# A change to a kernel

A Trainium2 kernel in Tile for eight cores. Each change is traced through the code before it is run; then its result is given, and at the end why.

## The inputs

From the reference program:

~~~python
kernel_name = 'mk_prb_d1_jaxref_r4_f7141c'
~~~

The reference program's inputs, by name, type and shape, before any split over the cores:

~~~text
L0_attn_input_tensor: bfloat16 [8, 512, 256]
L0_attn_ln_gamma: bfloat16 [256]
L0_attn_ln_beta: bfloat16 [256]
L0_attn_W_in: bfloat16 [256, 1160]
L0_attn_b_in: bfloat16 [1160]
L0_attn_A_log: bfloat16 [8]
L0_attn_D_skip: bfloat16 [8]
L0_attn_dt_bias: bfloat16 [8]
L0_attn_W_out: bfloat16 [512, 256]
L0_attn_b_out: bfloat16 [256]
L0_ffn_Wq: bfloat16 [256, 256]
L0_ffn_bq: bfloat16 [256]
L0_ffn_Wk: bfloat16 [256, 256]
L0_ffn_bk: bfloat16 [256]
L0_ffn_Wv: bfloat16 [256, 256]
L0_ffn_bv: bfloat16 [256]
L0_ffn_Wo: bfloat16 [256, 256]
L0_ffn_bo: bfloat16 [256]
L0_ffn_router_w: bfloat16 [256, 1]
L0_ffn_router_b: bfloat16 [1]
L0_ffn_W1: bfloat16 [4, 256, 1024]
L0_ffn_b1: bfloat16 [4, 1024]
L0_ffn_W2: bfloat16 [4, 1024, 256]
L0_ffn_b2: bfloat16 [4, 256]
L0_ffn_ln1_g: bfloat16 [256]
L0_ffn_ln1_b: bfloat16 [256]
L0_ffn_ln2_g: bfloat16 [256]
L0_ffn_ln2_b: bfloat16 [256]
~~~

## The kernel

This version passes the check below. Parts that the changes do not touch are left out, as marked.

~~~python
from concourse import bass, mybir
from concourse.bass import MemoryType
from concourse.libnrt import PhysicalAddress, physical_to_logical_core_id
from concourse.replica_groups import get_dma_mask_from_physical
BF = mybir.dt.bfloat16
F32 = mybir.dt.float32
F16 = mybir.dt.float16
I32 = mybir.dt.int32
ACT = mybir.ActivationFunctionType
OP = mybir.AluOpType
AX = mybir.AxisListType
EPS = 1e-5
def input_shard_spec():
    return {"L0_attn_input_tensor": (("core_a", "core_b", "hbm"), None, None)}
def bc(ap, dim, n):
    s = list(ap.shape)
    return ap.unsqueeze(dim).broadcast_to(s[:dim] + [n] + s[dim:])
def to_rank0(arm):
    rank = arm.logical % 8
    chip = arm.pa.phys - arm.pa.phys % 8
    (dst,) = [c for c in range(chip, chip + 8) if physical_to_logical_core_id(c, arm.node_id_4) == arm.logical - rank]
    pa = PhysicalAddress.from_phys(dst, node_id=arm.node_id_4)
    return rank, pa, (0xFFFF if rank == 0 else get_dma_mask_from_physical(arm.pa.phys, dst))
def kernel(tc, ins, outs):
    nc = tc.nc
    V, S, T, G = nc.vector, nc.scalar, nc.tensor, nc.gpsimd
    A = {k[8:]: v for k, v in ins.items() if k.startswith("L0_attn_")}
    F = {k[7:]: v for k, v in ins.items() if k.startswith("L0_ffn_")}
# ... lines 29 to 32 left out
    with es:
        cst = es.enter_context(tc.tile_pool(name="cst", bufs=1))
        sm = es.enter_context(tc.tile_pool(name="sm", bufs=2))
        hp = es.enter_context(tc.tile_pool(name="hp", bufs=2))
        es_m = contextlib.ExitStack()
        es_a = contextlib.ExitStack()
        pha = es_a.enter_context(tc.tile_pool(name="pha", bufs=1))
        wk = es_a.enter_context(tc.tile_pool(name="wk", bufs=2))
        def ct(shape, dt, name):
            return cst.tile(shape, dt, name=name, tag=name)
        def at(shape, dt, name):
            return pha.tile(shape, dt, name=name, tag=name)
        one_bf = ct([128, 128], BF, "one_bf")
        V.memset(one_bf[:], 1.0)
        ident = ct([128, 128], BF, "ident")
        G.affine_select(out=ident[:], in_=one_bf[:], pattern=[[-1, 128]], compare_op=OP.is_equal, fill=0.0, base=0, channel_multiplier=1)
        hm = ct([128, 8], F32, "hm")
        V.memset(hm[:], 1.0)
        G.affine_select(out=hm[:], in_=hm[:], pattern=[[-16, 8]], compare_op=OP.is_ge, fill=0.0, base=0, channel_multiplier=1)
        G.affine_select(out=hm[:], in_=hm[:], pattern=[[16, 8]], compare_op=OP.is_ge, fill=0.0, base=15, channel_multiplier=-1)
        hmx = ct([128, 2], F32, "hmx")
        V.tensor_reduce(out=hmx[:], in_=hm[:].rearrange("p (i j) -> p j i", j=2), axis=AX.X, op=OP.add)
        nhalf = ct([128, 8], F32, "nhalf")
        V.memset(nhalf[:], -0.5)
        x_sb = ct([128, 4, 256], BF, "x_sb")
        def load_w(name, src, eng, kd, n):
            t = (at if name in ("win", "wq", "wkk", "wv", "wout") else ct)([128, kd, n], BF, name)
            eng.dma_start(out=t[:], in_=src.rearrange("(k p) n -> p k n", p=128))
            return t
        vr = ct([16, 128], BF, "vr")
        def row(r, src, n):
            nc.sync.dma_start(out=vr[r:r + n, :], in_=src.rearrange("(r c) -> r c", c=128))
        def bcast(name, src, n):
            t = ct([128, n], BF, name)
            nc.sync.dma_start(out=t[:], in_=bc(src, 0, 128))
            return t
        for tb in range(4):
            (nc.sync if tb % 2 == 0 else nc.scalar).dma_start(out=x_sb[:, tb, :], in_=x_in[0, tb * 128:(tb + 1) * 128, :])
        wq = load_w("wq", F["Wq"][:, :], nc.scalar, 2, 256)
        wkk = load_w("wkk", F["Wk"][:, :], nc.scalar, 2, 256)
        row(0, A["ln_gamma"][:], 2)
        row(2, A["ln_beta"][:], 2)
        row(6, F["bq"][:], 2)
        row(8, F["bk"][:], 2)
        row(10, F["bv"][:], 2)
        row(4, A["b_in"][1024:1152], 1)
        nc.sync.dma_start(out=vr[5:6, 0:64], in_=A["b_in"][1088:1152].unsqueeze(0))
        nc.sync.dma_start(out=vr[5:6, 64:128], in_=A["b_in"][1024:1088].unsqueeze(0))
        win = at([128, 2, 1160], BF, "win")
        nc.sync.dma_start(out=win[:, :, 1024:1160], in_=A["W_in"][:, 1024:1160].rearrange("(k p) n -> p k n", p=128))
        dtb_b = bcast("dtb_b", A["dt_bias"][:], 8)
        binc_b = bcast("binc_b", A["b_in"][1024:1160], 136)
        alog_b = bcast("alog_b", A["A_log"][:], 8)
        vr2 = ct([32, 128], BF, "vr2")
        wv = load_w("wv", F["Wv"][:, :], nc.sync, 2, 256)
        nc.sync.dma_start(out=win[:, :, 512:1024], in_=A["W_in"][:, 512:1024].rearrange("(k p) n -> p k n", p=128))
        dsk_b = bcast("dsk_b", A["D_skip"][:], 8)
        bin_b = bcast("bin_b", A["b_in"][512:1024], 512)
        brow = ct([128, 1024], BF, "brow")
        G.memset(brow[:], 0.0)
        nc.sync.dma_start(out=brow[0:1, 0:512], in_=A["b_in"][0:512].unsqueeze(0))
# ... lines 94 to 98 left out
        nc.sync.dma_start(out=brow[1:2, 768:1024], in_=F["ln2_b"][:].unsqueeze(0))
        g1_b = bcast("g1_b", F["ln1_g"][:], 256)
        b1l_b = bcast("b1l_b", F["ln1_b"][:], 256)
        g2_b = bcast("g2_b", F["ln2_g"][:], 256)
        rw_b = bcast("rw_b", F["router_w"].rearrange("a b -> (a b)"), 256)
        nc.sync.dma_start(out=vr2[:], in_=F["b1"].rearrange("e (r c) -> (e r) c", c=128))
# ... lines 105 to 117 left out
        G.affine_select(out=row0[:], in_=one_bf[:], pattern=[[0, 128]], compare_op=OP.is_ge, fill=0.0, base=0, channel_multiplier=-1)
        row1 = ct([128, 128], BF, "row1")
        G.affine_select(out=row1[:], in_=one_bf[:], pattern=[[0, 128]], compare_op=OP.is_ge, fill=0.0, base=1, channel_multiplier=-1)
        tri_bf = ct([128, 128], BF, "tri_bf")
        G.affine_select(out=tri_bf[:], in_=one_bf[:], pattern=[[1, 128]], compare_op=OP.is_ge, fill=0.0, base=0, channel_multiplier=-1)
        tri_h = ct([128, 128], F16, "tri_h")
        G.affine_select(out=tri_h[:], in_=one_h[:], pattern=[[1, 128]], compare_op=OP.is_ge, fill=0.0, base=0, channel_multiplier=-1)
        u_h = ct([128, 128], F16, "u_h")
        G.affine_select(out=u_h[:], in_=one_h[:], pattern=[[-1, 128]], compare_op=OP.is_gt, fill=0.0, base=0, channel_multiplier=1)
        def ln_stats(src, name, n):
            st = ct([128, n, 6], F32, name + "st")
            mv = ct([128, n, 2], F32, name + "mv")
            for i in range(n):
                V.bn_stats(out=st[:, i, :], in_=src(i))
            for i in range(n):
                V.bn_aggr(out=mv[:, i, :], in_=st[:, i, :])
            return mv
        psA = es_a.enter_context(tc.tile_pool(name="psA", bufs=4, space=MemoryType.PSUM))
        psS = es_a.enter_context(tc.tile_pool(name="psS", bufs=2, space=MemoryType.PSUM))
        def pA(dt=F32, n=512):
            return psA.tile([128, n], dt, name="pA", tag="pA")
        def warm(n):
            wm = pA()
            for i in range(n):
                T.matmul(wm[:, 0:128], lhsT=one_bf[:], rhs=one_bf[:], start=True, stop=True)
# ... lines 143 to 146 left out
        V.tensor_scalar(out=ve[:, 0:4], in0=mv[:, :, 1], scalar1=EPS, scalar2=None, op0=OP.add)
        V.scalar_tensor_tensor(out=ve[:, 4:8], in0=ve[:, 0:4], scalar=EPS, in1=mv[:, :, 1], op0=OP.mult, op1=OP.add)
        S.activation(out=ve[:], in_=ve[:], func=ACT.Ln)
        S.activation(out=rs[:], in_=ve[:], func=ACT.Exp, scale=-0.5)
# ... lines 151 to 157 left out
        def do_nmb(i):
            V.tensor_scalar(out=nmb[:, i, :], in0=x_sb[:, i, :], scalar1=mv[:, i, 0:1], scalar2=rs[:, 4 + i:5 + i], op0=OP.subtract, op1=OP.mult)
# ... lines 160 to 162 left out
        for kd in range(2):
            pt = pA(BF, 1024)
            for tb in range(4):
                T.transpose(pt[:, tb * 128:(tb + 1) * 128], xnb[:, tb, kd * 128:(kd + 1) * 128], ident[:])
            if kd == 0:
                S.copy(out=xT[:, kd, :], in_=pt[:, 0:512])
            else:
                V.tensor_copy(out=xT[:, kd, :], in_=pt[:, 0:512])
        for i in range(1, 4):
            do_nmb(i)
        vc = ct([128, 16], F32, "vc")
        pt = pA(BF, 1024)
        T.transpose(pt[:, 0:12], vr[0:12, :], ident[0:12, 0:12])
        V.tensor_copy(out=vc[:, 0:12], in_=pt[:, 0:12])
        b1c = ct([128, 32], F32, "b1c")
        def do_b1c():
            pt = pA(BF, 1024)
            T.transpose(pt[:, 0:32], vr2[:], ident[0:32, 0:32])
            V.tensor_copy(out=b1c[:], in_=pt[:, 0:32])
        bq4 = ct([128, 2], F32, "bq4")
        V.tensor_scalar(out=bq4[:], in0=vc[:, 6:8], scalar1=0.25, scalar2=None, op0=OP.mult)
        qT = at([128, 2, 512], BF, "qT")
        kz = at([128, 2, 2, 512], BF, "kz")
        bkm = ct([128, 2, 2], F32, "bkm")
        for j in range(2):
            V.tensor_scalar(out=bkm[:, j, :], in0=vc[:, 8:10], scalar1=hmx[:, j:j + 1], scalar2=None, op0=OP.mult)
        vaug = at([128, 4, 16, 17], BF, "vaug")
        G.memset(vaug[:, :, :, 16:17], 1.0)
        def proj_fm(w, m):
            p = pA()
            for kd in range(2):
                T.matmul(p[:], lhsT=w[:, kd, m * 128:(m + 1) * 128], rhs=xT[:, kd, :], start=(kd == 0), stop=(kd == 1))
            return p
        def do_q(m):
            p = proj_fm(wq, m)
            def post():
                S.activation(out=qT[:, m, :], in_=p[:], func=ACT.Identity, bias=bq4[:, m:m + 1], scale=0.25)
            act_q.append(post)
        def do_k(m):
            p = proj_fm(wkk, m)
            def mask(j):
                V.tensor_scalar(out=kz[:, j, m, :], in0=p[:], scalar1=hmx[:, j:j + 1], scalar2=bkm[:, j, m:m + 1], op0=OP.mult, op1=OP.add)
            mask(0)
            return lambda: mask(1)
        def do_v(kb):
            p = pA()
            for kd in range(2):
                T.matmul(p[:, 0:256], lhsT=xT[:, kd, kb * 128:(kb + 1) * 128], rhs=wv[:, kd, :], start=(kd == 0), stop=(kd == 1))
            src = p[:, 0:256].rearrange("p (h d) -> p h d", d=16)
            V.tensor_copy(out=vaug[:, kb, :, 0:16], in_=src)
        def do_uT():
            for kd in range(2):
                pt = pA(BF, 1024)
                for tb in range(4):
                    T.transpose(pt[:, tb * 128:(tb + 1) * 128], nmb[:, tb, kd * 128:(kd + 1) * 128], ident[:])
                if kd == 0:
                    V.tensor_scalar(out=uT[:, kd, :], in0=pt[:, 0:512], scalar1=vc[:, kd:kd + 1], scalar2=vc[:, 2 + kd:3 + kd], op0=OP.mult, op1=OP.add)
                else:
                    S.activation(out=uT[:, kd, :], in_=pt[:, 0:512], func=ACT.Identity, scale=vc[:, kd:kd + 1], bias=vc[:, 2 + kd:3 + kd])
        for i in range(4):
            G.tensor_scalar(out=xn[:, i, :], in0=x_sb[:, i, :], scalar1=mv[:, i, 0:1], scalar2=rs[:, i:i + 1], op0=OP.subtract, op1=OP.mult)
# ... lines 224 to 228 left out
        G.tensor_tensor(out=dI[:], in0=bc(ident[:], 1, 8), in1=bc(dsk_b[:], 2, 128), op=OP.mult)
# ... lines 230 to 236 left out
        def do_dt():
            V.tensor_tensor(out=dbias[:], in0=binc_b[:, 128:136], in1=dtb_b[:], op=OP.add)
            for tb in range(4):
                p = pA()
                for kd in range(2):
                    T.matmul(p[:, 0:136], lhsT=uT[:, kd, tb * 128:(tb + 1) * 128], rhs=win[:, kd, 1024:1160], start=(kd == 0), stop=(kd == 1))
                V.tensor_tensor(out=dtp[:, tb, :], in0=p[:, 128:136], in1=dbias[:], op=OP.add)
                V.tensor_tensor(out=btm[:, tb, 0:64], in0=p[:, 0:64], in1=binc_b[:, 0:64], op=OP.add)
            V.scalar_tensor_tensor(out=dab[:], in0=dtf, scalar=-1.0, in1=dtf, op0=OP.mult, op1=OP.min)
            S.activation(out=dab[:], in_=dab[:], func=ACT.Exp)
            S.activation(out=dab[:], in_=dab[:], func=ACT.Ln, bias=1.0)
        def do_dt2():
            V.scalar_tensor_tensor(out=dtv[:].rearrange("p a b -> p (a b)"), in0=dtf, scalar=0.0, in1=dab[:], op0=OP.max, op1=OP.add)
            V.tensor_tensor(out=dtt[:], in0=dtv[:], in1=bc(aneg[:], 1, 4), op=OP.mult)
            V.tensor_scalar(out=dta[:], in0=dtt[:], scalar1=-1.0, scalar2=-60000.0, op0=OP.mult, op1=OP.max)
        def do_dec():
            pd = pA()
            dflat = dta[:].rearrange("p a b -> p (a b)")
            T.matmul(pd[:, 0:32], lhsT=tri_h[:], rhs=dflat, start=True, stop=True)
            T.matmul(pd[:, 32:64], lhsT=u_h[:], rhs=dflat, start=True, stop=True)
            T.matmul(pd[:, 64:96], lhsT=one_h[:], rhs=dflat, start=True, stop=True)
            S.preload_act_table_set("exp_and_others")
            S.activation(out=dec[:].rearrange("p a b c -> p (a b c)"), in_=pd[:, 0:96], func=ACT.Exp)
        attn = ct([128, 4, 256], BF, "attn")
        aT = ct([128, 2, 512], BF, "aT")
        x1 = ct([128, 4, 256], F32, "x1")
        x1T = ct([128, 2, 512], BF, "x1T")
        keys = ct([128, 4], F32, "keys")
        msk = ct([128, 4, 4], F32, "msk")
        l1 = ct([128, 4, 2], F32, "l1")
        rs1 = ct([128, 4], F32, "rs1")
        def ln1_t(tb, ps, on_act):
            pt = ps(BF, 1024)
            for kd in range(2):
                T.transpose(pt[:, kd * 128:(kd + 1) * 128], attn[:, tb, kd * 128:(kd + 1) * 128], ident[:])
            for kd in range(2):
                if on_act and kd:
                    S.activation(out=aT[:, kd, tb * 128:(tb + 1) * 128], in_=pt[:, kd * 128:(kd + 1) * 128], func=ACT.Identity, bias=vc[:, 10 + kd:11 + kd])
                else:
                    V.tensor_scalar(out=aT[:, kd, tb * 128:(tb + 1) * 128], in0=pt[:, kd * 128:(kd + 1) * 128], scalar1=vc[:, 10 + kd:11 + kd], scalar2=None, op0=OP.add)
        def ln1_w(tb, ps):
            p = ps()
            T.matmul(p[:, 0:256], lhsT=row0[:], rhs=brow[:, 512:768], start=True, stop=False)
            for kd in range(2):
                T.matmul(p[:, 0:256], lhsT=aT[:, kd, tb * 128:(tb + 1) * 128], rhs=wo[:, kd, :], start=False, stop=(kd == 1))
            V.tensor_tensor(out=x1[:, tb, :], in0=p[:, 0:256], in1=xn[:, tb, :], op=OP.add)
            st = sm.tile([128, 6], F32, name="st", tag="st")
            V.bn_stats(out=st[:], in_=x1[:, tb, :])
            V.bn_aggr(out=l1[:, tb, :], in_=st[:])
        def rstd(dst, mvs, n):
            v2 = sm.tile([128, 4], F32, name="v2", tag="v2")
            V.tensor_scalar(out=v2[:, 0:n], in0=mvs, scalar1=EPS, scalar2=None, op0=OP.add)
            G.tensor_tensor(out=dst, in0=v2[:, 0:n], in1=nhalf[:, 0:n], op=OP.pow)
        def ln1_n(tb, on_act):
            V.scalar_tensor_tensor(out=x1[:, tb, :], in0=x1[:, tb, :], scalar=l1[:, tb, 0:1], in1=g1_b[:], op0=OP.subtract, op1=OP.mult)
            V.scalar_tensor_tensor(out=x1[:, tb, :], in0=x1[:, tb, :], scalar=rs1[:, tb:tb + 1], in1=b1l_b[:], op0=OP.mult, op1=OP.add)
            x1b = sm.tile([128, 256], BF, name="x1b", tag="x1b")
            if on_act:
                S.copy(out=x1b[:], in_=x1[:, tb, :])
            else:
                G.tensor_copy(out=x1b[:], in_=x1[:, tb, :])
            return x1b
        def ln1_x(tb, ps, x1b, on_act):
            pt = ps(BF, 1024)
            for kd in range(2):
                T.transpose(pt[:, kd * 128:(kd + 1) * 128], x1b[:, kd * 128:(kd + 1) * 128], ident[:])
            dst = x1T[:, :, tb * 128:(tb + 1) * 128]
            src = pt[:, 0:256].rearrange("p (k t) -> p k t", k=2)
            if on_act:
                S.copy(out=dst, in_=src)
            else:
                V.tensor_copy(out=dst, in_=src)
            kj = sm.tile([128, 256], F32, name="kj", tag="kj")
            V.scalar_tensor_tensor(out=kj[:], in0=x1[:, tb, :], scalar=1.0, in1=rw_b[:], op0=OP.mult, op1=OP.mult, accum_out=keys[:, tb:tb + 1])
        def router(half):
            hs = slice(half * 2, half * 2 + 2)
            kk = sm.tile([128, 2], F32, name="kk", tag="kk")
            V.tensor_scalar(out=kk[:], in0=keys[:, hs], scalar1=rb_b[:, 0:1], scalar2=None, op0=OP.add)
            ki = sm.tile([128, 2], I32, name="ki", tag="ki")
            kf = sm.tile([128, 2], F32, name="kf", tag="kf")
            gt = sm.tile([128, 2], F32, name="gt", tag="gt")
            V.tensor_copy(out=ki[:], in_=kk[:])
            V.tensor_copy(out=kf[:], in_=ki[:])
            V.tensor_tensor(out=gt[:], in0=kf[:], in1=kk[:], op=OP.is_gt)
            V.tensor_tensor(out=ki[:], in0=kf[:], in1=gt[:], op=OP.subtract)
            V.tensor_scalar(out=ki[:], in0=ki[:], scalar1=3, scalar2=None, op0=OP.bitwise_and)
            V.tensor_copy(out=kf[:], in_=ki[:])
            for e in range(4):
                V.tensor_scalar(out=msk[:, e, hs], in0=kf[:], scalar1=float(e), scalar2=None, op0=OP.is_equal)
        act_q = []
        def flush(n=99):
            for _ in range(min(n, len(act_q))):
                act_q.pop(0)()
        wcb = at([128, 2, 128], BF, "wcb")
        G.tensor_copy(out=wcb[:, :, 0:64], in_=win[:, :, 1088:1152])
        G.tensor_copy(out=wcb[:, :, 64:128], in_=win[:, :, 1024:1088])
# ... lines 333 to 335 left out
        def do_bc():
            p = pA()
            for kd in range(2):
                T.matmul(p[:], lhsT=win[:, kd, 1024:1152], rhs=uT[:, kd, :], start=(kd == 0), stop=(kd == 1))
            V.tensor_scalar(out=bT[0:64, :], in0=p[0:64, :], scalar1=vc[0:64, 4:5], scalar2=None, op0=OP.add)
            p = pA()
            for kd in range(2):
                T.matmul(p[:], lhsT=wcb[:, kd, :], rhs=uT[:, kd, :], start=(kd == 0), stop=(kd == 1))
            V.tensor_scalar(out=cT[:], in0=p[:], scalar1=vc[:, 5:6], scalar2=None, op0=OP.add)
# ... lines 345 to 349 left out
        def hv(ap):
            return ap.rearrange("p (h d) -> p h d", d=64)
        def do_xs(tb):
            if tb == 0:
                V.tensor_tensor(out=ded[:], in0=dec[:, 1], in1=dtv[:], op=OP.mult)
            p = pA()
            for kd in range(2):
                T.matmul(p[:], lhsT=uT[:, kd, tb * 128:(tb + 1) * 128], rhs=win[:, kd, 512:1024], start=(kd == 0), stop=(kd == 1))
            V.tensor_tensor(out=xs[:, tb, :], in0=p[:], in1=bin_b[:], op=OP.add)
            G.tensor_tensor(out=hv(dtx[:, tb, :]), in0=hv(xs[:, tb, :]), in1=bc(dtv[:, tb, :], 2, 64), op=OP.mult)
            G.tensor_tensor(out=hv(dtxe[:, tb, :]), in0=hv(xs[:, tb, :]), in1=bc(ded[:, tb, :], 2, 64), op=OP.mult)
        def do_z(tb):
            p = pA()
            T.matmul(p[:], lhsT=row0[:], rhs=brow[:, 0:512], start=True, stop=False)
            for kd in range(2):
                T.matmul(p[:], lhsT=uT[:, kd, tb * 128:(tb + 1) * 128], rhs=win[:, kd, 0:512], start=False, stop=(kd == 1))
            def post():
                th = wk.tile([128, 512], BF, name="th", tag="th")
                S.activation(out=th[:], in_=p[:], func=ACT.Tanh, scale=0.5)
                V.scalar_tensor_tensor(out=sz[:, tb, :], in0=th[:], scalar=1.0, in1=p[:], op0=OP.add, op1=OP.mult)
            act_q.append(post)
        yT = at([128, 4, 512], BF, "yT")
        ss = {"bf": None, "f": None}
        drs = {}
        def do_dr(c):
            drs[c] = wk.tile([128, 8, 128], F16, name="dr", tag="dr")
            G.tensor_tensor(out=drs[c][:], in0=bc(tri_h[:], 1, 8), in1=bc(dta[:, c, :], 2, 128), op=OP.mult)
# ... lines 377 to 380 left out
        def do_gm(c):
            cs = slice(c * 128, (c + 1) * 128)
            pg = pA()
            T.matmul(pg[:, 0:128], lhsT=bT[:, cs], rhs=cT[:, cs], start=True, stop=True)
            gms[c] = wk.tile([128, 128], BF, name="gm", tag="gm")
            V.tensor_tensor(out=gms[c][:], in0=pg[:, 0:128], in1=tri_bf[:], op=OP.mult)
        def do_L(c, hh):
            if hh == 0:
                Ls[c] = wk.tile([128, 8, 128], BF, name="L", tag="L")
                Ms[c] = wk.tile([128, 8, 128], BF, name="M", tag="M")
            L, M = Ls[c], Ms[c]
            pl = pA()
            T.matmul(pl[:], lhsT=u_h[:], rhs=drs[c][:, hh * 4:hh * 4 + 4, :].rearrange("p a b -> p (a b)"), start=True, stop=True)
            def post():
                S.activation(out=L[:, hh * 4:hh * 4 + 4, :].rearrange("p a b -> p (a b)"), in_=pl[:], func=ACT.Exp)
                V.tensor_tensor(out=M[:, hh * 4:hh * 4 + 4, :], in0=L[:, hh * 4:hh * 4 + 4, :], in1=bc(gms[c][:], 1, 4), op=OP.mult)
            act_q.append(post)
        yis = {}
        def do_yi(c):
            pi = pA()
            T.matmul(pi[:], lhsT=cT[:, c * 128:(c + 1) * 128], rhs=ss["bf"][:], start=True, stop=True)
            yis[c] = wk.tile([128, 512], BF, name="yi", tag="yi")
            V.tensor_tensor(out=hv(yis[c][:]), in0=hv(pi[:]), in1=bc(dec[:, 0, c, :], 2, 64), op=OP.mult)
        def do_y(c):
            py = pA()
            for h in range(8):
                hs = slice(h * 64, (h + 1) * 64)
                T.matmul(py[:, hs], lhsT=Ms[c][:, h, :], rhs=dtx[:, c, hs], start=True, stop=False)
                T.matmul(py[:, hs], lhsT=dI[:, h, :], rhs=xs[:, c, hs], start=False, stop=True)
            y = ys[c] = wk.tile([128, 512], BF, name="y", tag="y")
            if c == 0:
                V.tensor_tensor(out=y[:], in0=py[:], in1=sz[:, c, :], op=OP.mult)
            else:
                V.tensor_tensor(out=y[:], in0=py[:], in1=yis[c][:], op=OP.add)
                V.tensor_tensor(out=y[:], in0=y[:], in1=sz[:, c, :], op=OP.mult)
        def do_yT(c):
            pt = pA(BF, 1024)
            for j in range(4):
                T.transpose(pt[:, j * 128:(j + 1) * 128], ys[c][:, j * 128:(j + 1) * 128], ident[:])
            act_q.append(lambda: S.mul(out=yT[:, :, c * 128:(c + 1) * 128], in_=pt[:, 0:512].rearrange("p (j t) -> p j t", j=4), mul=0.5))
        def do_state(c):
            ps = pA()
            T.matmul(ps[:], lhsT=btm[:, c, :], rhs=dtxe[:, c, :], start=True, stop=True)
            nf = wk.tile([128, 512], F32, name="st_f", tag="st_f")
            nb = wk.tile([128, 512], BF, name="st_bf", tag="st_bf")
            if ss["f"] is None:
                V.tensor_copy(out=nf[:], in_=ps[:])
            else:
                tmp = wk.tile([128, 512], F32, name="sttmp", tag="sttmp")
                G.tensor_tensor(out=hv(tmp[:]), in0=hv(ss["f"][:]), in1=bc(dec[:, 2, c, :], 2, 64), op=OP.mult)
                V.tensor_tensor(out=nf[:], in0=tmp[:], in1=ps[:], op=OP.add)
            G.tensor_copy(out=nb[:], in_=nf[:])
            ss["f"], ss["bf"] = nf, nb
        base = ct([128, 4, 256], F32, "base")
        xx = at([128, 4, 256], F32, "xx")
        def do_xx(i):
            G.tensor_tensor(out=xx[:, i, :], in0=x_sb[:, i, :], in1=xn[:, i, :], op=OP.add)
        def do_base(tb):
            p = pA()
            T.matmul(p[:, 0:256], lhsT=row1[:], rhs=brow[:, 768:1024], start=True, stop=False)
            for j in range(4):
                T.matmul(p[:, 0:256], lhsT=yT[:, j, tb * 128:(tb + 1) * 128], rhs=wout[:, j, :], start=False, stop=(j == 3))
            do_xx(tb)
            V.tensor_tensor(out=base[:, tb, :], in0=p[:, 0:256], in1=xx[:, tb, :], op=OP.add)
        o_sb = ct([128, 4, 2, 4, 2], F32, "o_rz")
        ptp = es_a.enter_context(tc.tile_pool(name="ptp", bufs=6))
# ... lines 447 to 449 left out
        bint = ct([1, 1], I32, "bint")
        def check_z(half):
            z = o_sb[:, half * 2:half * 2 + 2].rearrange("p a b c d -> p (a b c d)")
            V.tensor_reduce(out=lim[:, half, 0:1], in_=z, axis=AX.X, op=OP.max)
            V.tensor_reduce(out=lim[:, half, 1:2], in_=z, axis=AX.X, op=OP.min)
            V.tensor_scalar(out=bad[:, half:half + 1], in0=lim[:, half, 1:2], scalar1=1e-30, scalar2=None, op0=OP.is_lt)
            V.scalar_tensor_tensor(out=badb[:, half:half + 1], in0=lim[:, half, 0:1], scalar=1e20, in1=bad[:, half:half + 1], op0=OP.is_gt, op1=OP.add)
        def flag():
            pz = pA()
            for half in range(2):
                T.matmul(pz[0:1, 0:1], lhsT=one_bf[:, 0:1], rhs=badb[:, half:half + 1], start=(half == 0), stop=(half == 1))
            V.tensor_copy(out=bint[:], in_=pz[0:1, 0:1])
        def do_scores(half, m, j, kp):
            sc = [psS.tile([128, 2, 2, 256], F32, name="sc", tag="sc") for _ in range(2)]
# ... lines 464 to 469 left out
            for a in range(2):
                pt = ptp.tile([128, 2, 2, 256], BF, name="pt", tag="pt")
# ... lines 472 to 476 left out
            return pts
        def do_pv(half, m, j, pts):
            op = pA()
            o = op[:, 0:136].rearrange("p (q i c) -> p q i c", q=2, i=4)
            for i in range(4):
                for q in range(2):
                    for kb in range(4):
                        T.matmul(o[:, q, i, :], lhsT=pts[kb // 2][i // 2][:, i % 2, kb % 2, q * 128:(q + 1) * 128], rhs=vaug[:, kb, m * 8 + 2 * i + j, :], start=(kb == 0), stop=(kb == 3))
            qs = slice(half * 2, half * 2 + 2)
            rz = o_sb[:, qs, m, :, j]
            V.reciprocal(out=rz, in_=o[:, :, :, 16])
            V.tensor_tensor(out=attn[:, qs, m * 128:(m + 1) * 128].rearrange("p q (i j d) -> p q i j d", j=2, d=16)[:, :, :, j, :], in0=o[:, :, :, 0:16], in1=bc(rz, 3, 16), op=OP.mult)
            if m == 1 and j == 1 and half == 0:
                check_z(half)
        def relu(out, p, col, on_act):
            if on_act:
                S.activation(out=out, in_=p, func=ACT.Relu, bias=col)
            else:
                V.tensor_scalar(out=out, in0=p, scalar1=col, scalar2=0.0, op0=OP.add, op1=OP.max)
        def ffn0(e):
            box = {}
            def up(f2, late=False):
                if f2 == 0:
                    box["h"] = hp.tile([128, 8, 256], BF, name="hT", tag="hT")
                hT = box["h"]
                p = pA()
                for i in range(2):
                    f = f2 * 2 + i
                    for kd in range(2):
                        T.matmul(p[:, i * 256:(i + 1) * 256], lhsT=w1[:, e, kd, f * 128:(f + 1) * 128], rhs=x1T[:, kd, 0:256], start=(kd == 0), stop=(kd == 1))
                for i in range(2):
                    f = f2 * 2 + i
                    r = (hT[:, f, :], p[:, i * 256:(i + 1) * 256], b1c[:, e * 8 + f:e * 8 + f + 1])
                    if late:
                        relu(*r, True)
                    elif i == 0 and f2 % 2 == 0:
                        act_q.append(lambda r=r: relu(*r, True))
                    else:
                        relu(*r, False)
            def down(q):
                hT = box["h"]
                p = pA()
                T.matmul(p[:, 0:256], lhsT=row0[:], rhs=b2r[:, e * 256:(e + 1) * 256], start=True, stop=False)
                for f in range(8):
                    T.matmul(p[:, 0:256], lhsT=hT[:, f, q * 128:(q + 1) * 128], rhs=w2[:, e, f, :], start=False, stop=(f == 7))
                V.scalar_tensor_tensor(out=x1[:, q, :], in0=p[:, 0:256], scalar=msk[:, e, q:q + 1], in1=x1[:, q, :], op0=OP.mult, op1=OP.add)
            return [lambda late=False: up(0, late), lambda late=False: up(1, late), lambda late=False: up(2, late), lambda late=False: up(3, late), lambda: down(0), lambda: down(1)]
        def ln1_blk(tb, ps, on_act):
            box = []
            return [
                lambda: ln1_t(tb, ps, on_act),
                lambda: (ln1_w(tb, ps), rstd(rs1[:, tb:tb + 1], l1[:, tb:tb + 1, 1], 1)),
                lambda: box.append(ln1_n(tb, on_act)),
                lambda: ln1_x(tb, ps, box[0], on_act),
            ]
        def ln1(half, ps, on_act):
            blk = [ln1_blk(half * 2 + q, ps, on_act) for q in range(2)]
            return [lambda i=i: (blk[0][i](), blk[1][i]()) for i in range(4)] + [lambda: router(half)]
        def pF(dt=F32, n=1024):
            return psS.tile([128, 2 * n if dt == BF else 1024], dt, name="sc", tag="sc")
        def safe_softmax():
            rv = nc.values_load(bint[0:1, 0:1], min_val=0, max_val=256)
            kh = at([128, 2, 512], BF, "kh")
            qs = at([128, 2, 128], BF, "qs")
# ... lines 541 to 545 left out
            a_s = at([128, 256], BF, "a_s")
            aTs = at([128, 2, 128], BF, "aTs")
            x1s = at([128, 256], F32, "x1s")
            sts = at([128, 6], F32, "sts")
# ... lines 550 to 555 left out
            with tc.If(rv > 0, preferred_fallthrough_block=False):
# ... lines 557 to 560 left out
                with tc.For_i(0, 16, 1) as hd:
# ... lines 562 to 565 left out
                    with tc.For_i(0, 4, 1) as qb:
# ... lines 567 to 571 left out
                        S.activation(out=pf[:, 0:512], in_=sc[:, 0:512], func=ACT.Exp, bias=nm[:, 0:1])
                        tp = pF(BF)
                        for kb in range(4):
                            T.transpose(tp[:, kb * 128:(kb + 1) * 128], pf[:, kb * 128:(kb + 1) * 128], ident[:])
                        V.tensor_copy(out=pf[:, 512:1024], in_=tp[:, 0:512])
                        o = pF()
                        for kb in range(4):
                            T.matmul(o[:, 0:17], lhsT=pf[:, 512 + kb * 128:512 + (kb + 1) * 128], rhs=vs[:, kb, :], start=(kb == 0), stop=(kb == 3))
                        V.reciprocal(out=rz[:], in_=o[:, 16:17])
                        V.tensor_scalar(out=attn[:].rearrange("p q d -> p (q d)")[:, bass.ds(qb * 256 + hd * 16, 16)], in0=o[:, 0:16], scalar1=rz[:, 0:1], scalar2=None, op0=OP.mult)
                with tc.For_i(0, 4, 1) as tb:
                    V.tensor_copy(out=a_s[:], in_=attn[:, bass.ds(tb, 1), :].rearrange("p a d -> p (a d)"))
                    tp = pF(BF)
                    for kd in range(2):
                        T.transpose(tp[:, kd * 128:(kd + 1) * 128], a_s[:, kd * 128:(kd + 1) * 128], ident[:])
                    for kd in range(2):
                        V.tensor_scalar(out=aTs[:, kd, :], in0=tp[:, kd * 128:(kd + 1) * 128], scalar1=vc[:, 10 + kd:11 + kd], scalar2=None, op0=OP.add)
                    p = pF()
                    T.matmul(p[:, 0:256], lhsT=row0[:], rhs=brow[:, 512:768], start=True, stop=False)
                    for kd in range(2):
                        T.matmul(p[:, 0:256], lhsT=aTs[:, kd, :], rhs=wo[:, kd, :], start=False, stop=(kd == 1))
                    V.tensor_tensor(out=x1s[:], in0=p[:, 0:256], in1=xn[:, bass.ds(tb, 1), :].rearrange("p a d -> p (a d)"), op=OP.add)
                    V.bn_stats(out=sts[:], in_=x1s[:])
                    V.bn_aggr(out=l1s[:, 0:2], in_=sts[:])
                    V.tensor_scalar(out=l1s[:, 2:3], in0=l1s[:, 1:2], scalar1=EPS, scalar2=None, op0=OP.add)
                    G.tensor_tensor(out=l1s[:, 3:4], in0=l1s[:, 2:3], in1=nhalf[:, 0:1], op=OP.pow)
                    V.scalar_tensor_tensor(out=x1s[:], in0=x1s[:], scalar=l1s[:, 0:1], in1=g1_b[:], op0=OP.subtract, op1=OP.mult)
                    V.scalar_tensor_tensor(out=x1s[:], in0=x1s[:], scalar=l1s[:, 3:4], in1=b1l_b[:], op0=OP.mult, op1=OP.add)
                    V.tensor_copy(out=a_s[:], in_=x1s[:])
                    V.tensor_copy(out=x1[:, bass.ds(tb, 1), :].rearrange("p a d -> p (a d)"), in_=x1s[:])
                    tp = pF(BF)
                    for kd in range(2):
                        T.transpose(tp[:, kd * 128:(kd + 1) * 128], a_s[:, kd * 128:(kd + 1) * 128], ident[:])
                    V.tensor_copy(out=x1T[:, :, bass.ds(tb * 128, 128)], in_=tp[:, 0:256].rearrange("p (k t) -> p k t", k=2))
                    V.scalar_tensor_tensor(out=kjs[:], in0=x1s[:], scalar=1.0, in1=rw_b[:], op0=OP.mult, op1=OP.mult, accum_out=keys[:, bass.ds(tb, 1)])
                router(0)
                with tc.For_i(0, 4, 1) as e:
                    acc = pF()
                    for q in range(2):
                        T.matmul(acc[:, q * 512:q * 512 + 256], lhsT=row0[:], rhs=b2r[:, bass.ds(e * 256, 256)], start=True, stop=False)
                    with tc.For_i(0, 8, 1) as f:
                        V.tensor_copy(out=w1s[:], in_=w1[:, bass.ds(e, 1), :, bass.ds(f * 128, 128)].rearrange("p a k n -> p (a k) n"))
                        V.tensor_copy(out=w2s[:], in_=w2[:].rearrange("p e f n -> p (e f n)")[:, bass.ds(e * 2048 + f * 256, 256)])
# ... lines 615 to 620 left out
                    for q in range(2):
                        T.matmul(acc[:, q * 512:q * 512 + 256], lhsT=row0[:], rhs=zz[:], start=False, stop=True)
                        V.scalar_tensor_tensor(out=x1[:, q, :], in0=acc[:, q * 512:q * 512 + 256], scalar=msk[:].rearrange("p e t -> p (e t)")[:, bass.ds(e * 4 + q, 1)], in1=x1[:, q, :], op0=OP.mult, op1=OP.add)
        ff = [ffn0(e) for e in range(4)]
        def P(fn, *a):
            return lambda: fn(*a)
        def L2(c):
            return lambda: (do_L(c, 0), do_L(c, 1), do_dr(c + 1) if c < 3 else None)
        def xg(c):
            return lambda: (do_xs(c), do_gm(c))
        la = ln1(0, pA, False)
        plan = [
            [P(warm, 14), do_dt],
            [do_dt2, P(do_v, 0), P(do_v, 1), P(do_v, 2), P(do_v, 3), do_bc, do_dec, P(do_dr, 0), P(do_xs, 0)],
            [P(do_gm, 0), lambda: do_k(1)(), P(do_q, 1), L2(0)],
            [xg(1), P(do_z, 0)],
            [P(do_y, 0), L2(1)],
            [P(do_state, 0), xg(2), P(do_yT, 0), P(do_z, 1)],
            [P(do_yi, 1), P(do_y, 1), P(do_base, 0), L2(2), do_b1c],
            [P(do_state, 1), xg(3), P(do_yT, 1), P(do_z, 2)],
            [P(do_yi, 2), P(do_y, 2), la[0], P(do_base, 1), L2(3)],
            [la[1], P(do_state, 2), P(do_yT, 2), P(do_z, 3)],
            [la[2], P(do_yi, 3), P(do_y, 3), P(do_base, 2)],
            [la[3], ff[0][0], ff[0][1], ff[0][2], la[4], P(do_yT, 3)],
            [ff[0][3], ff[0][4], P(do_base, 3), ff[1][0], ff[1][1], ff[1][2]],
            [ff[0][5], ff[1][3], ff[2][0], ff[2][1]],
            [ff[1][4], ff[2][2], ff[2][3]],
            [ff[1][5], ff[3][0], ff[3][1]],
        ]
        warm(8)
        do_q(0)
        flush()
        k1 = do_k(0)
        do_uT()
        k1()
        S.activation(out=aneg[:], in_=alog_b[:], func=ACT.Exp)
        es_m.close()
        es_m.enter_context(tc.manual_schedule(engines=man))
        steps = [(half, m, j, kp) for half in range(2) for m in range(2) for j in range(2) for kp in range(2)]
        prev = None
        cur = []
        for s, (half, m, j, kp) in enumerate(steps):
            flush(1)
            cur.append(do_scores(half, m, j, kp))
            if prev is not None:
                do_pv(*prev)
                prev = None
            if kp == 1:
                prev = (half, m, j, cur)
                cur = []
            for f in plan[s]:
                f()
        flush()
        do_pv(*prev)
        b2, b3 = ln1_blk(2, pA, True), ln1_blk(3, pA, True)
        def late(f):
            return lambda: f(True)
        for f in [late(ff[3][2]), b2[0], b3[0], late(ff[3][3]), b2[1], b3[1], P(check_z, 1), ff[2][4], b2[2], b3[2], P(warm, 10), flag, ff[2][5], P(warm, 6), b2[3], ff[3][4], b3[3], ff[3][5], P(warm, 8)]:
            f()
        es_m.close()
        safe_softmax()
        es_a.close()
        psW = es.enter_context(tc.tile_pool(name="psW", bufs=3, space=MemoryType.PSUM))
        psB = es.enter_context(tc.tile_pool(name="psB", bufs=4, space=MemoryType.PSUM))
        def pB(dt=F32, n=512):
            return psB.tile([128, n], dt, name="pB", tag="pB")
# ... lines 687 to 689 left out
        def ffn1(tb, e):
            ts = slice(tb * 128, tb * 128 + 128)
            box = []
            def up():
                hT = hp.tile([128, 8, 256], BF, name="hT", tag="hT")
                box.append(hT)
                for f4 in range(2):
                    p = pB()
                    for i in range(4):
                        f = f4 * 4 + i
                        for kd in range(2):
                            T.matmul(p[:, i * 128:(i + 1) * 128], lhsT=w1[:, e, kd, f * 128:(f + 1) * 128], rhs=x1T[:, kd, ts], start=(kd == 0), stop=(kd == 1))
                    for i in range(4):
                        f = f4 * 4 + i
                        relu(hT[:, f, 0:128], p[:, i * 128:(i + 1) * 128], b1c[:, e * 8 + f:e * 8 + f + 1], f % 2 == 0)
            def down():
                hT = box[0]
                p = psW.tile([128, 256], F32, name="pW", tag="pW")
                T.matmul(p[:], lhsT=row0[:], rhs=b2r[:, e * 256:(e + 1) * 256], start=True, stop=False)
                for f in range(8):
                    T.matmul(p[:], lhsT=hT[:, f, 0:128], rhs=w2[:, e, f, :], start=False, stop=(f == 7))
                V.scalar_tensor_tensor(out=x1[:, tb, :], in0=p[:], scalar=msk[:, e, tb:tb + 1], in1=x1[:, tb, :], op0=OP.mult, op1=OP.add)
            return up, down
        every = ct([128, 4, 8, 256], BF, "every")
        cc = es.enter_context(tc.collective(replica_groups=[list(range(8))], shared_outs=[every[:]], sems=4))
        def ln2(tb):
            st = sm.tile([128, 6], F32, name="st", tag="st")
            V.bn_stats(out=st[:], in_=x1[:, tb, :])
            V.bn_aggr(out=l2[:, tb, :], in_=st[:])
            rstd(rs2[:, tb:tb + 1], l2[:, tb, 1:2], 1)
            V.scalar_tensor_tensor(out=x1[:, tb, :], in0=x1[:, tb, :], scalar=l2[:, tb, 0:1], in1=g2_b[:], op0=OP.subtract, op1=OP.mult)
            V.scalar_tensor_tensor(out=mine[:, tb, :], in0=x1[:, tb, :], scalar=rs2[:, tb:tb + 1], in1=base[:, tb, :], op0=OP.mult, op1=OP.add)
            for arm in tc.SwitchCoreId([mybir.EngineType.Pool]):
                rank, pa, mask = to_rank0(arm)
                cc.remote_dma(every[:, tb, rank, :], mine[:, tb, :], remote_sem=cc.sems[tb], pid=pa.pnc, routing_id=pa.rid, dma_engine_mask=mask)
            with tc.If(pid == 0):
                cc.wait_inc(cc.sems[tb], 96, acquire=[every[:, tb]])
                nc.sync.dma_start(out=outs[0][:, tb * 128:(tb + 1) * 128, :].rearrange("r p d -> p r d"), in_=every[:, tb])
        router(1)
        units = [(tb, *ffn1(tb, e)) for tb in (2, 3) for e in range(4)]
        units[0][1]()
        for n, (tb, up, down) in enumerate(units):
            if n + 1 < len(units):
                units[n + 1][1]()
            down()
# ... lines 735 to 741 left out
~~~

## The check

Each version is built for the chip and then run in the instruction-level simulator with its race detector on. The run must end, and the outputs must be finite and agree with the reference within bounds. A version can fail by a data race, a semaphore race, a deadlock, NaN or inf, wrong values, a read of memory that it has not written, or a refusal by the build. The simulator fills memory that was never written with NaN and refuses most reads of bytes that still belong to an earlier tile. Tile gives a tile its slot at its first write; tiles of one tag take their slots in the order in which the code first writes them, while other ready work may be reordered; a deadlock over slots is found when the kernel is built.

## Change 1, to the kernel above

~~~diff
--- before.py
+++ after.py
@@ -54,6 +54,9 @@
         V.tensor_reduce(out=hmx[:], in_=hm[:].rearrange("p (i j) -> p j i", j=2), axis=AX.X, op=OP.add)
         nhalf = ct([128, 8], F32, "nhalf")
         V.memset(nhalf[:], -0.5)
+        eidx = ct([128, 4, 2], F32, "eidx")
+        for e in range(4):
+            G.memset(eidx[:, e, :], float(e))
         x_sb = ct([128, 4, 256], BF, "x_sb")
         def load_w(name, src, eng, kd, n):
             t = (at if name in ("win", "wq", "wkk", "wv", "wout") else ct)([128, kd, n], BF, name)
@@ -74,7 +77,6 @@
         row(2, A["ln_beta"][:], 2)
         row(6, F["bq"][:], 2)
         row(8, F["bk"][:], 2)
-        row(10, F["bv"][:], 2)
         row(4, A["b_in"][1024:1152], 1)
         nc.sync.dma_start(out=vr[5:6, 0:64], in_=A["b_in"][1088:1152].unsqueeze(0))
         nc.sync.dma_start(out=vr[5:6, 64:128], in_=A["b_in"][1024:1088].unsqueeze(0))
@@ -84,6 +86,7 @@
         binc_b = bcast("binc_b", A["b_in"][1024:1160], 136)
         alog_b = bcast("alog_b", A["A_log"][:], 8)
         vr2 = ct([32, 128], BF, "vr2")
+        bv_b = bcast("bv_b", F["bv"][:], 256)
         wv = load_w("wv", F["Wv"][:, :], nc.sync, 2, 256)
         nc.sync.dma_start(out=win[:, :, 512:1024], in_=A["W_in"][:, 512:1024].rearrange("(k p) n -> p k n", p=128))
         dsk_b = bcast("dsk_b", A["D_skip"][:], 8)
@@ -172,8 +175,8 @@
             do_nmb(i)
         vc = ct([128, 16], F32, "vc")
         pt = pA(BF, 1024)
-        T.transpose(pt[:, 0:12], vr[0:12, :], ident[0:12, 0:12])
-        V.tensor_copy(out=vc[:, 0:12], in_=pt[:, 0:12])
+        T.transpose(pt[:, 0:10], vr[0:10, :], ident[0:10, 0:10])
+        V.tensor_copy(out=vc[:, 0:10], in_=pt[:, 0:10])
         b1c = ct([128, 32], F32, "b1c")
         def do_b1c():
             pt = pA(BF, 1024)
@@ -209,7 +212,7 @@
             for kd in range(2):
                 T.matmul(p[:, 0:256], lhsT=xT[:, kd, kb * 128:(kb + 1) * 128], rhs=wv[:, kd, :], start=(kd == 0), stop=(kd == 1))
             src = p[:, 0:256].rearrange("p (h d) -> p h d", d=16)
-            V.tensor_copy(out=vaug[:, kb, :, 0:16], in_=src)
+            V.tensor_tensor(out=vaug[:, kb, :, 0:16], in0=src, in1=bv_b[:].rearrange("p (h d) -> p h d", d=16), op=OP.add)
         def do_uT():
             for kd in range(2):
                 pt = pA(BF, 1024)
@@ -265,15 +268,13 @@
         msk = ct([128, 4, 4], F32, "msk")
         l1 = ct([128, 4, 2], F32, "l1")
         rs1 = ct([128, 4], F32, "rs1")
-        def ln1_t(tb, ps, on_act):
+        def ln1_t(half, ps):
             pt = ps(BF, 1024)
             for kd in range(2):
-                T.transpose(pt[:, kd * 128:(kd + 1) * 128], attn[:, tb, kd * 128:(kd + 1) * 128], ident[:])
-            for kd in range(2):
-                if on_act and kd:
-                    S.activation(out=aT[:, kd, tb * 128:(tb + 1) * 128], in_=pt[:, kd * 128:(kd + 1) * 128], func=ACT.Identity, bias=vc[:, 10 + kd:11 + kd])
-                else:
-                    V.tensor_scalar(out=aT[:, kd, tb * 128:(tb + 1) * 128], in0=pt[:, kd * 128:(kd + 1) * 128], scalar1=vc[:, 10 + kd:11 + kd], scalar2=None, op0=OP.add)
+                for q in range(2):
+                    c = (kd * 2 + q) * 128
+                    T.transpose(pt[:, c:c + 128], attn[:, half * 2 + q, kd * 128:(kd + 1) * 128], ident[:])
+            V.tensor_copy(out=aT[:, :, half * 256:(half + 1) * 256], in_=pt[:, 0:512].rearrange("p (k t) -> p k t", k=2))
         def ln1_w(tb, ps):
             p = ps()
             T.matmul(p[:, 0:256], lhsT=row0[:], rhs=brow[:, 512:768], start=True, stop=False)
@@ -287,14 +288,12 @@
             v2 = sm.tile([128, 4], F32, name="v2", tag="v2")
             V.tensor_scalar(out=v2[:, 0:n], in0=mvs, scalar1=EPS, scalar2=None, op0=OP.add)
             G.tensor_tensor(out=dst, in0=v2[:, 0:n], in1=nhalf[:, 0:n], op=OP.pow)
-        def ln1_n(tb, on_act):
+        def ln1_n(tb):
             V.scalar_tensor_tensor(out=x1[:, tb, :], in0=x1[:, tb, :], scalar=l1[:, tb, 0:1], in1=g1_b[:], op0=OP.subtract, op1=OP.mult)
-            V.scalar_tensor_tensor(out=x1[:, tb, :], in0=x1[:, tb, :], scalar=rs1[:, tb:tb + 1], in1=b1l_b[:], op0=OP.mult, op1=OP.add)
             x1b = sm.tile([128, 256], BF, name="x1b", tag="x1b")
-            if on_act:
-                S.copy(out=x1b[:], in_=x1[:, tb, :])
-            else:
-                G.tensor_copy(out=x1b[:], in_=x1[:, tb, :])
+            V.scalar_tensor_tensor(out=x1b[:], in0=x1[:, tb, :], scalar=rs1[:, tb:tb + 1], in1=b1l_b[:], op0=OP.mult, op1=OP.add)
+            G.tensor_scalar(out=x1[:, tb, :], in0=x1[:, tb, :], scalar1=rs1[:, tb:tb + 1], scalar2=None, op0=OP.mult)
+            G.tensor_tensor(out=x1[:, tb, :], in0=x1[:, tb, :], in1=b1l_b[:], op=OP.add)
             return x1b
         def ln1_x(tb, ps, x1b, on_act):
             pt = ps(BF, 1024)
@@ -321,8 +320,7 @@
             V.tensor_tensor(out=ki[:], in0=kf[:], in1=gt[:], op=OP.subtract)
             V.tensor_scalar(out=ki[:], in0=ki[:], scalar1=3, scalar2=None, op0=OP.bitwise_and)
             V.tensor_copy(out=kf[:], in_=ki[:])
-            for e in range(4):
-                V.tensor_scalar(out=msk[:, e, hs], in0=kf[:], scalar1=float(e), scalar2=None, op0=OP.is_equal)
+            V.tensor_tensor(out=msk[:, :, hs], in0=bc(kf[:], 1, 4), in1=eidx[:], op=OP.is_equal)
         act_q = []
         def flush(n=99):
             for _ in range(min(n, len(act_q))):
@@ -417,7 +415,12 @@
             pt = pA(BF, 1024)
             for j in range(4):
                 T.transpose(pt[:, j * 128:(j + 1) * 128], ys[c][:, j * 128:(j + 1) * 128], ident[:])
-            act_q.append(lambda: S.mul(out=yT[:, :, c * 128:(c + 1) * 128], in_=pt[:, 0:512].rearrange("p (j t) -> p j t", j=4), mul=0.5))
+            dst = yT[:, :, c * 128:(c + 1) * 128]
+            src = pt[:, 0:512].rearrange("p (j t) -> p j t", j=4)
+            if c < 2:
+                V.tensor_scalar(out=dst, in0=src, scalar1=0.5, scalar2=None, op0=OP.mult)
+            else:
+                act_q.append(lambda: S.mul(out=dst, in_=src, mul=0.5))
         def do_state(c):
             ps = pA()
             T.matmul(ps[:], lhsT=btm[:, c, :], rhs=dtxe[:, c, :], start=True, stop=True)
@@ -521,17 +524,20 @@
                     T.matmul(p[:, 0:256], lhsT=hT[:, f, q * 128:(q + 1) * 128], rhs=w2[:, e, f, :], start=False, stop=(f == 7))
                 V.scalar_tensor_tensor(out=x1[:, q, :], in0=p[:, 0:256], scalar=msk[:, e, q:q + 1], in1=x1[:, q, :], op0=OP.mult, op1=OP.add)
             return [lambda late=False: up(0, late), lambda late=False: up(1, late), lambda late=False: up(2, late), lambda late=False: up(3, late), lambda: down(0), lambda: down(1)]
-        def ln1_blk(tb, ps, on_act):
-            box = []
-            return [
-                lambda: ln1_t(tb, ps, on_act),
-                lambda: (ln1_w(tb, ps), rstd(rs1[:, tb:tb + 1], l1[:, tb:tb + 1, 1], 1)),
-                lambda: box.append(ln1_n(tb, on_act)),
-                lambda: ln1_x(tb, ps, box[0], on_act),
-            ]
         def ln1(half, ps, on_act):
-            blk = [ln1_blk(half * 2 + q, ps, on_act) for q in range(2)]
-            return [lambda i=i: (blk[0][i](), blk[1][i]()) for i in range(4)] + [lambda: router(half)]
+            box = {}
+            def n(tb):
+                box[tb] = ln1_n(tb)
+            a, b = half * 2, half * 2 + 1
+            w = [lambda tb=tb: (ln1_w(tb, ps), rstd(rs1[:, tb:tb + 1], l1[:, tb:tb + 1, 1], 1)) for tb in (a, b)]
+            return {
+                "t": lambda: ln1_t(half, ps),
+                "w": lambda: (w[0](), w[1]()),
+                "n": lambda: (n(a), n(b)),
+                "x0": lambda: ln1_x(a, ps, box[a], on_act),
+                "x1": lambda: ln1_x(b, ps, box[b], on_act),
+                "r": lambda: router(half),
+            }
         def pF(dt=F32, n=1024):
             return psS.tile([128, 2 * n if dt == BF else 1024], dt, name="sc", tag="sc")
         def safe_softmax():
@@ -584,8 +590,7 @@
                     tp = pF(BF)
                     for kd in range(2):
                         T.transpose(tp[:, kd * 128:(kd + 1) * 128], a_s[:, kd * 128:(kd + 1) * 128], ident[:])
-                    for kd in range(2):
-                        V.tensor_scalar(out=aTs[:, kd, :], in0=tp[:, kd * 128:(kd + 1) * 128], scalar1=vc[:, 10 + kd:11 + kd], scalar2=None, op0=OP.add)
+                    V.tensor_copy(out=aTs[:].rearrange("p k t -> p (k t)"), in_=tp[:, 0:256])
                     p = pF()
                     T.matmul(p[:, 0:256], lhsT=row0[:], rhs=brow[:, 512:768], start=True, stop=False)
                     for kd in range(2):
@@ -605,6 +610,7 @@
                     V.tensor_copy(out=x1T[:, :, bass.ds(tb * 128, 128)], in_=tp[:, 0:256].rearrange("p (k t) -> p k t", k=2))
                     V.scalar_tensor_tensor(out=kjs[:], in0=x1s[:], scalar=1.0, in1=rw_b[:], op0=OP.mult, op1=OP.mult, accum_out=keys[:, bass.ds(tb, 1)])
                 router(0)
+                router(1)
                 with tc.For_i(0, 4, 1) as e:
                     acc = pF()
                     for q in range(2):
@@ -632,20 +638,20 @@
         plan = [
             [P(warm, 14), do_dt],
             [do_dt2, P(do_v, 0), P(do_v, 1), P(do_v, 2), P(do_v, 3), do_bc, do_dec, P(do_dr, 0), P(do_xs, 0)],
-            [P(do_gm, 0), lambda: do_k(1)(), P(do_q, 1), L2(0)],
-            [xg(1), P(do_z, 0)],
-            [P(do_y, 0), L2(1)],
-            [P(do_state, 0), xg(2), P(do_yT, 0), P(do_z, 1)],
-            [P(do_yi, 1), P(do_y, 1), P(do_base, 0), L2(2), do_b1c],
-            [P(do_state, 1), xg(3), P(do_yT, 1), P(do_z, 2)],
-            [P(do_yi, 2), P(do_y, 2), la[0], P(do_base, 1), L2(3)],
-            [la[1], P(do_state, 2), P(do_yT, 2), P(do_z, 3)],
-            [la[2], P(do_yi, 3), P(do_y, 3), P(do_base, 2)],
-            [la[3], ff[0][0], ff[0][1], ff[0][2], la[4], P(do_yT, 3)],
-            [ff[0][3], ff[0][4], P(do_base, 3), ff[1][0], ff[1][1], ff[1][2]],
-            [ff[0][5], ff[1][3], ff[2][0], ff[2][1]],
-            [ff[1][4], ff[2][2], ff[2][3]],
-            [ff[1][5], ff[3][0], ff[3][1]],
+            [lambda: do_k(1)(), P(do_q, 1), P(do_gm, 0)],
+            [L2(0), P(do_z, 0)],
+            [xg(1)],
+            [P(do_state, 0), P(do_y, 0), P(do_z, 1)],
+            [L2(1), P(do_yT, 0)],
+            [xg(2), P(do_yi, 1), P(do_base, 0)],
+            [P(do_state, 1), P(do_y, 1), P(do_z, 2), la["t"]],
+            [la["w"], L2(2), P(do_yT, 1)],
+            [la["n"], xg(3), P(do_yi, 2), P(do_base, 1)],
+            [P(do_state, 2), P(do_y, 2), P(do_z, 3), do_b1c, la["x0"], la["x1"]],
+            [ff[0][0], ff[0][1], la["r"], L2(3), P(do_yT, 2)],
+            [ff[0][2], ff[0][3], P(do_yi, 3), P(do_base, 2)],
+            [ff[0][4], P(do_y, 3), ff[1][0]],
+            [ff[0][5], P(do_yT, 3), ff[1][1], ff[1][2]],
         ]
         warm(8)
         do_q(0)
@@ -672,11 +678,13 @@
                 f()
         flush()
         do_pv(*prev)
-        b2, b3 = ln1_blk(2, pA, True), ln1_blk(3, pA, True)
+        lb = ln1(1, pA, True)
         def late(f):
             return lambda: f(True)
-        for f in [late(ff[3][2]), b2[0], b3[0], late(ff[3][3]), b2[1], b3[1], P(check_z, 1), ff[2][4], b2[2], b3[2], P(warm, 10), flag, ff[2][5], P(warm, 6), b2[3], ff[3][4], b3[3], ff[3][5], P(warm, 8)]:
+        for f in [late(ff[1][3]), lb["t"], late(ff[2][0]), lb["w"], P(check_z, 1), ff[1][4], lb["n"], late(ff[2][1]), ff[1][5], flag, late(ff[2][2]), lb["x0"], lb["x1"], P(do_base, 3),
+                  ff[2][3], ff[3][0], lb["r"], ff[2][4], ff[3][1], ff[2][5], ff[3][2], ff[3][3], ff[3][4], ff[3][5]]:
             f()
+        flush()
         es_m.close()
         safe_softmax()
         es_a.close()
@@ -725,7 +733,6 @@
             with tc.If(pid == 0):
                 cc.wait_inc(cc.sems[tb], 96, acquire=[every[:, tb]])
                 nc.sync.dma_start(out=outs[0][:, tb * 128:(tb + 1) * 128, :].rearrange("r p d -> p r d"), in_=every[:, tb])
-        router(1)
         units = [(tb, *ffn1(tb, e)) for tb in (2, 3) for e in range(4)]
         units[0][1]()
         for n, (tb, up, down) in enumerate(units):
~~~

### Trace

1. The hunks in order.
   - `eidx` [128,4,2] F32 is new, filled by four GpSimd memsets.
   - `row(10, F["bv"])` goes, `bv_b` [128,256] BF arrives by DMA, and the `vr` transpose shrinks to 10 rows.
   - `do_v` adds `bv_b` into `vaug`.
   - `ln1_t` handles a half: four transposes into one `pA` tile, one copy to `aT`.
   - `ln1_n` writes `x1b` from VectorE and finishes `x1` on GpSimd.
   - `router` writes `msk` with one compare.
   - `do_yT` uses VectorE for c<2, and `act_q` otherwise.
   - `ln1` returns a dict; `ln1_blk` goes.
   - The `safe_softmax` path drops the bias add and gains `router(1)`.
   - `plan` is reordered, the late list rewritten, a `flush()` added after it, and the later `router(1)` removed.

2. `vr` and `vc`. Does the shorter transpose read an unwritten row? Rows 0-1, 2-3, 4, 5 (two halves), 6-7 and 8-9 each have a DMA. The readers use `vc` columns 0 to 9: gamma 0-1, beta 2-3, 4, 5, `bq4` 6-7, `bkm` 8-9. Both printed readers of columns 10-11 are removed. This closes.

3. The bias. Attention rows are (sum of P·v)/Z, with Z from the ones column 16 of `vaug`. Adding bv to every v adds exactly bv to the quotient, which is what `ln1_t` used to add. `do_v` has one PSUM input (`src`) and one SBUF input, within the one-PSUM-input limit that the Trainium skill's PSUM page gives for VectorE. The fallback's `vs` lines are left out, so whether its values come from `vaug` is not visible.

4. `ln1_t`. Columns c = 0, 128, 256, 384 hold (kd,q) = (0,0), (0,1), (1,0), (1,1). The view `(k t)` with k=2 gives 256 tokens per kd, matching `aT[:, :, half*256:...]`. A BF tile of 1024 columns is 2 KiB, one bank. For half 0, `la["t"]` is in `plan[8]`, after `do_pv` of the pair ended at step 7. This closes.

5. `ln1_n` and `router`. `x1b` reads x1 before GpSimd rewrites it, an order Tile tracks. The GpSimd operands are all in SBUF, so its lack of a PSUM port does not matter. `bc(kf[:],1,4)` is [128,4,2], equal to `eidx` and to `msk[:, :, hs]`. In the fallback, `router(1)` reads `keys` after all four tb trips. The values are unchanged.

6. The main plan, without the queue. Does each consumer follow its producer? State 0 is at step 5 and yi1 at 7; state 1 at 8 and yi2 at 10; state 2 at 11 and yi3 at 13. xg1 at 4 precedes y1 at 8; xg2 at 7 precedes y2 at 11; xg3 at 10 precedes y3 at 14. The two-slot `wk` tags hold too: y2 at step 11 takes y0's slot, whose last reader is yT0 at step 6. `do_b1c` at 11 precedes `ff[0][0]` at 12. Program order is sound here.

7. The queue in the plan. Step 12 appends, in order, the `ff[0][0]` relu, L30, L31 and the yT2 scale: four posts. Step 13 runs `flush(1)`, then `do_scores`, then reaches `do_base(2)`, which reads `yT[:, j, 256:384]`. Are four posts emitted by then? `do_scores` is partly left out and may hold flushes. The earlier plan put three posts at step 11 and read yT3 at step 12, so at least three come out per step; a fourth cannot be shown. This remains open and carries no weight.

8. The late list, where no `do_scores` runs. Before it, `flush()` empties `act_q`. `late(...)` passes `late=True`, so `ff[1][3]`, `ff[2][0]`, `ff[2][1]`, `ff[2][2]` run all relus on ScalarE at once. `ff[2][3]` has f2=3, so both relus go to VectorE. All of `hT` for e=2 is therefore written before `ff[2][4]`. Expert 2 closes. `do_base(3)` reads yT3, whose post came out at the preceding `flush()`.

9. Expert 3 in the late list. `ff[3][0]` is not wrapped, so f() gives `late=False`. In `up(0)`, `box["h"]` becomes a new `hT` tile. For i=0, f=0: `elif i == 0 and f2 % 2 == 0: act_q.append(lambda r=r: relu(*r, True))`, and nothing is emitted. For i=1, f=1: VectorE writes `hT[:, 1, :]`, and the tile gets its slot. `ff[3][1]` writes f=2 and f=3 on VectorE. `ff[3][2]` has f2=2: f=4 is queued, f=5 written. `ff[3][3]` writes f=6 and f=7. At that point `act_q` = [f=0, f=4].

10. The reader. `ff[3][4]` is `down(0)`: `for f in range(8): T.matmul(... lhsT=hT[:, f, q * 128:(q + 1) * 128] ...)`. The first trip reads `hT[:, 0, 0:128]`; trip f=4 reads `hT[:, 4, 0:128]`. Does any line between `ff[3][0]` and here flush? The intervening entries are `lb["r"]`, `ff[2][4]`, `ff[3][1]`, `ff[2][5]`, `ff[3][2]`, `ff[3][3]`; `router`, `up` and `down` are printed in full and none calls `flush`. The loop body is only `f()`. The added `flush()` stands after the loop, so it emits the two relus after `down(0)` and `down(1)`. Tile orders accesses by program order, so the relus become writes after those reads.

11. What the bytes hold. Tag `hT` has two slots (`hp` bufs=2), so e=3 takes the slot of e=1, whose last read is `ff[1][5]`. Slices f=0 and f=4 of the new tile have no write, and still hold expert 1's data. The earlier list had wrapped `ff[3][2]` as late, and `ff[3][0]` was in `plan[15]` before a `flush()`; the rewrite loses both protections.

12. Could a slot deadlock come first? The `pA` tiles of `ff[3][0]` and `ff[3][2]` stay held until their posts, which must follow both downs. Tile allocates from a free pool, so two of four slots stay usable for `ff[3][1]`, `ff[3][3]` and the downs, each freed by its VectorE readers. Strict rotation would give a cycle at `ff[3][2]`, but the free pool makes that less likely.

13. Weighing. The fault in steps 9-11 holds on every schedule and needs no hidden line: `down(0)` of expert 3 reads two slices of `hT` that nothing in this tile has written. Step 7 could give the same class earlier through yT. The forecast is a refused read of unwritten or stale bytes, with a slot deadlock as the lesser alternative.

Verdict before the run: it reads memory that it has not written, or goes out of bounds (chance of passing: 4 in 100).

### Result

The version read memory that it had not written, or went out of bounds.

~~~text
concourse.bass_interp.WorkerFailure: Worker process crashed during simulation: 1 (exit code 1), 2 (exit code 1), 3 (exit code 1), 4 (exit code 1), 5 (exit code 1), 6 (exit code 1), 7 (exit code 1), 8 (exit code 1)
Worker 1 raised RuntimeError: Attempt to read data for sbuf tensor hT_1530 (id: 182) accessed memory that's potentially conflicting with
- hT_1318 (line 503, id: 170)
(The other workers' errors are in this exception's `raised`, and on stderr.)
~~~

## Trying a fix

Steps 9 to 11 found it: hT_1530 is expert 3's tile; hT_1318 (line 503, id: 170) is expert 1's, the slot's earlier owner. Wrapping both queueing entries in `late` writes slices 0 and 4 first. Step 7's open `yT` read has the same shape, so `do_base(2)` moves one step.

~~~diff
--- before.py
+++ after.py
@@ -650,6 +650,6 @@
             [P(do_state, 2), P(do_y, 2), P(do_z, 3), do_b1c, la["x0"], la["x1"]],
             [ff[0][0], ff[0][1], la["r"], L2(3), P(do_yT, 2)],
-            [ff[0][2], ff[0][3], P(do_yi, 3), P(do_base, 2)],
-            [ff[0][4], P(do_y, 3), ff[1][0]],
+            [ff[0][2], ff[0][3], P(do_yi, 3)],
+            [ff[0][4], P(do_y, 3), P(do_base, 2), ff[1][0]],
             [ff[0][5], P(do_yT, 3), ff[1][1], ff[1][2]],
         ]
@@ -683,5 +683,5 @@
             return lambda: f(True)
         for f in [late(ff[1][3]), lb["t"], late(ff[2][0]), lb["w"], P(check_z, 1), ff[1][4], lb["n"], late(ff[2][1]), ff[1][5], flag, late(ff[2][2]), lb["x0"], lb["x1"], P(do_base, 3),
-                  ff[2][3], ff[3][0], lb["r"], ff[2][4], ff[3][1], ff[2][5], ff[3][2], ff[3][3], ff[3][4], ff[3][5]]:
+                  ff[2][3], late(ff[3][0]), lb["r"], ff[2][4], ff[3][1], ff[2][5], late(ff[3][2]), ff[3][3], ff[3][4], ff[3][5]]:
             f()
         flush()
~~~

All eight slices of expert 3's `hT` are now written before `down(0)`, and both `pA` tiles are released without the final `flush()`. With three posts leaving per step, the queue entering step 14 holds at most two, so `yT` block 2 is ready for `do_base(2)`. The move adds one `pA` user to step 14. The remaining risk lies in left-out lines, mainly the fallback's `vs` and the flushes in `do_scores`, and in numbers never reached before. Chance of passing: 84 in 100.

The patched version passed the check.

The pass confirms that wrapping `ff[3][0]` and `ff[3][2]` cures the fault; the patched version was not run on a chip. It gives up the split between engines for f=0, 1, 4 and 5: the relus for f=1 and f=5 move from VectorE to ScalarE. The `flush()` after the loop now finds an empty queue. The move of `do_base(2)` was not run alone, so its need is unproven. The message names no experts; expert 1's tile follows from slot order.

## Why change 1 failed

The deciding rule is the check's: most reads of bytes that still belong to an earlier tile are refused, and this matmul's read is one of them. Tile orders accesses as the code emits them, so a relu that waits in `act_q` counts as a write only once it is popped. Before the change, `ff[3][0]` stood in the last plan step, ahead of a `flush()`, and `ff[3][2]` was wrapped in `late`.

A chip would be harmed: by the code's order, expert 3's sum would take stale activations for two of its eight slices (not run).

The trace in hindsight. Steps 9 to 11 decided it, and the message confirms the stale read.

Step 7 is right at "at least three come out per step; a fourth cannot be shown". In the original plan the two relus and yT3's post of step 11 had to come out before `do_base(3)` at step 12. The patched version moves `do_base(2)` to step 14, where three per step are enough, so its pass does not show whether a fourth post came out in time at step 13.

Step 12 left a slot deadlock open as less likely; the simulated run of the failing version shows that the build went through. Step 3's doubt about `vs` rests on left-out lines. The pass does not settle it: the fallback runs only where `rv > 0`, and nothing printed shows that the check's inputs reach it.

To carry over. When calls that queue part of their writes are moved out of a loop that flushes the queue, check that each queued write is emitted before the first read of the bytes that it fills, and that a flush added afterwards is not placed behind the reader.
